# A change to a kernel

A Trainium2 kernel in raw Bass. Each change is traced through the code before it is run; then its result is given, and at the end why.

## The inputs

From the reference program:

~~~python
kernel_name = 'mk_vit_tower_d1_tok_img768_r4_f1c994'
~~~

The reference program's inputs, by name, type and shape:

~~~text
x: float32 [64, 3, 96, 96]
L0_tok_W: float32 [192, 768]
L0_tok_b: float32 [192]
L0_tok_pos_emb: float32 [36, 192]
L0_attn_A_log: float32 [192, 16]
L0_attn_D_param: float32 [192]
L0_attn_W_bc: float32 [192, 32]
L0_attn_W_dt: float32 [192, 48]
L0_attn_W_dtp: float32 [48, 192]
L0_attn_b_dt: float32 [192]
L0_attn_rms_scale: float32 [192]
L0_ffn_Wg: float32 [192, 4]
L0_ffn_bg: float32 [4]
L0_ffn_Wge: float32 [4, 192, 8]
L0_ffn_bge: float32 [4, 8]
L0_ffn_W1: float32 [32, 192, 768]
L0_ffn_b1: float32 [32, 768]
L0_ffn_W2: float32 [32, 768, 192]
L0_ffn_b2: float32 [32, 192]
~~~

## The kernel

This version passes the check below. Parts that the changes do not touch are left out, as marked.

~~~python
from contextlib import ExitStack
import concourse.bass as bass
from concourse import mybir
F32 = mybir.dt.float32
F32R = mybir.dt.float32r
BF16 = mybir.dt.bfloat16
I32 = mybir.dt.int32
ACT = mybir.ActivationFunctionType
ALU = mybir.AluOpType
AX_X = mybir.AxisListType.X
LN2 = 0.6931471805599453
BATCH, CH, IMG, PATCH = 64, 3, 96, 16
HP = IMG // PATCH
WP = IMG // PATCH
SEQ = HP * WP
D = 192
# ... lines 17 to 20 left out
Q = 4
QB = BATCH // Q
QT = QB * SEQ
HT = QT // 2
TP = QB * HP
NCH = FLAT // 128
DB = D // 64
UC = 8
PAD = SEQ + 1
GROUPS, PER = 4, 8
NE = GROUPS * PER
M = 768
MC = M // 128
NR = GROUPS + NE
ROWW = D + NE
# ... lines 36 to 41 left out
MID = 2
DUPS = (("l", 0), ("l", 1), ("u", 0), ("u", 1), ("l", 2), ("u", 2))
WRING = 4
def tower(nc, t, out):
    ctx = ExitStack()
    with ctx:
# ... lines 48 to 51 left out
        rows_dram = nc.dram_tensor("rows_dram", (TOK + BLK, ROWW), F32, kind="Internal").ap()
        acc_dram = nc.dram_tensor("acc_dram", (TOK + BLK, D), F32, kind="Internal").ap()
        ps = ctx.enter_context(nc.psum_tensor("ps", [128, 8, 512], F32))
        ident = sb("ident", [128, 128])
        zero = sb("zero", [128, ROWW])
        iota = sb("iota", [128, 128])
        iota_p = sb("iota_p", [128, 1])
        tok_id = sb("tok_id", [TP, Q * WP])
        pad_id = sb("pad_id", [128, 1])
        carry = sb("carry", [128, NE])
        maskf = sb("maskf", [TP, Q * WP, NE])
        rank = sb("rank", [TP, Q * WP, NE])
# ... lines 64 to 85 left out
        b2 = sb("b2", [NE, D])
# ... lines 87 to 102 left out
        fs = sb("fs", [TP, WP, D])
        hs = sb("hs", [TP, WP, D])
# ... lines 105 to 132 left out
        h2 = hs
        row = sb("row", [TP, WP, ROWW])
# ... lines 135 to 146 left out
        grk = sb("grk", [TP, 2, WP, GROUPS])
        erk = spare(1536, 384).rearrange("p (a w e) -> p a w e", a=2, e=PER)
        gsel = sb("gsel", [TP, WP, GROUPS])
        esel = spare(1920, 192).rearrange("p (w e) -> p w e", e=PER)
        gz = sb("gz", [TP, WP])
        ez = sb("ez", [TP, WP * GROUPS])
        fac = sb("fac", [TP, WP, GROUPS])
        mask = sb("mask", [TP, WP + 1, NE], BF16)
        combt = xt[0:NE, 0]
        names = ("passed", "set_dve", "const_in", "pad_set", "made", "copied", "turned", "x_loaded", "x_split", "patch_t", "patch_c", "emb",
# ... lines 157 to 163 stand in the diff
        block = early.enter_context(nc.Block())
        NCONST = 19
        last_q = Q - 1
        NMADE = 24
        U = DB * UC
        ROUTE = 26
        HTS = HT // SEQ
        def tokens(ap, b=2):
            return ap.rearrange("p (s c) -> p s c", c=PAD)[:, :, 1:PAD]
        def by_block(x):
            return x[:].rearrange("p g (k c) -> p (g k) c", k=DB)
        def y_out(act, q, k):
            act.wait_ge(s["unit_y"], q * U + (k + 1) * UC)
            act.activation(yt[:, k, :].rearrange("p (b n) -> p b n", b=2), ps[0:64, 0:2, 0:HT], ACT.Copy)\
                .then_inc(s["y_c"], 1)
        def turn_tokens(pe, src, done="xn_t"):
            for g in range(WP):
                for kc, p in ((0, 128), (1, 64)):
                    last = pe.transpose(ps[0:p, 2 * kc + g // 3, (g % 3) * TP:(g % 3 + 1) * TP],
                                        src[:, g, 128 * kc:128 * kc + p], ident[0:TP, 0:TP])
            last.then_inc(s[done], 1)
        @block.sync
        def _(sp):
            n = [0]
            def load(dst, src):
                sp.dma_start(dst, src).then_inc(s["const_in"], 16)
                n[0] += 1
            img = t["x"].rearrange("(q b) c (h p) w -> q b h c (p w)", q=Q, h=HP)
# ... lines 192 to 208 left out
            load(b2[:], t["L0_ffn_b2"])
            sp.wait_ge(s["made"], 4)
            load(wdtp[0:RANK, :], t["L0_attn_W_dtp"])
            load(wdtp[64:65, :], t["L0_attn_b_dt"].rearrange("(a d) -> a d", a=1))
            assert n[0] == NCONST, n
            sp.dma_start(rows_dram[TOK:TOK + BLK, :], zero[:]).then_inc(s["pad_set"], 16)
            sp.dma_start(acc_dram[TOK:TOK + BLK, :], zero[:, 0:D]).then_inc(s["pad_set"], 16)
            def images(q):
                for c in range(CH):
                    src = img[q] if isinstance(q, int) else img[bass.ds(q, 1)].rearrange("a b h c n -> (a b) h c n")
                    sp.dma_start(x_in[:, c, :], src[:, :, c, :]).then_inc(s["x_loaded"], 16)
            def results(q):
# ... lines 221 to 233 stand in the diff
            images(1)
            with sp.Fori(0, last_q) as q:
                with sp.If(q < Q - 2):
                    sp.wait_ge(s["x_split"], (q + 2) * CH)
                    sp.sem_inc(s["passed"], 1)
# ... lines 239 to 244 stand in the diff
            def made(ins):
                n[0] += 1
                ins.then_inc(s["made"], 1)
                pool.wait_ge(s["made"], n[0])
            def cut(ap, pattern, base, mult, op=ALU.is_ge, fill=0.0):
                made(pool.affine_select(out=ap, in_=ap, compare_op=op, fill=fill, base=base,
                                        pattern=pattern, channel_multiplier=mult))
            made(pool.memset(zero[:], 0.0))
            made(pool.memset(zt[32:64, :], 0.0))
            made(pool.memset(zt[64:65, :], 1.0))
            made(pool.memset(wdtp[:], 0.0))
            made(pool.memset(ident[:], 0.0))
            cut(ident[:], [[-1, 128]], 0, 1, ALU.not_equal, 1.0)
# ... lines 258 to 274 left out
            cut(upper4[:], [[-1, GROUPS], [1, GROUPS]], -1, 0)
            pool.iota(rank_i[:], [[1, PER]], 0, 0, allow_small_or_imprecise_dtypes=True)
            pool.iota(iota[:], [[1, 128]], 0, 0, allow_small_or_imprecise_dtypes=True)
            pool.iota(iota_p[:], [[0, 1]], 0, 1, allow_small_or_imprecise_dtypes=True)
            pool.iota(pad_id[:], [[0, 1]], TOK + 1, 1, allow_small_or_imprecise_dtypes=True)
            pool.iota(tok_id[:], [[QT, Q], [1, WP]], 1, WP, allow_small_or_imprecise_dtypes=True)
            pool.memset(at[:], 0.0)
            pool.memset(wt[:], 0.0)
            pool.memset(dt_[:], 0.0)
# ... lines 284 to 296 stand in the diff
                def add_shifted(i):
                    pool.wait_ge(s["unit_w"], q * U + i + 1)
                    if i >= 2:
                        pool.wait_ge(s["unit_s"], q * U + i - 1)
                    pool.tensor_tensor(dt_[:, i % 2, 1:], wt[:, i % 2, 1:], wt[:, i % 2, :-1], ALU.add)\
                        .then_inc(s["unit_d"], 1)
                for i in range(U):
                    add_shifted(i)
                    if with_front:
# ... lines 306 to 312 stand in the diff
                units(q, True)
            units(last_q, False)
        @block.scalar
        def _(act):
            for j in range(NCH):
                act.wait_ge(s["turned"], j + 1)
                act.activation(w_t[:, j, :], ps[:, j % 4, 0:D], ACT.Copy).then_inc(s["copied"], 1)
            act.wait_ge(s["turned"], NCH + 1)
            act.wait_ge(s["set_dve"], 1)
            act.activation(abias[:], ps[:, 7, 0:UC * DB], ACT.Identity, bias=cols[:, 0:1], scale=-0.5)\
                .then_inc(s["copied"], 1)
            def split(q):
                act.wait_ge(s["x_loaded"], (q + 1) * 16 * CH)
                if not isinstance(q, int) or q >= 1:
                    act.wait_ge(s["emb"], q * WP)
                act.sem_inc(s["passed"], 1)
                for c in range(CH):
                    act.activation(x_p[:, :, c * PATCH * PATCH:(c + 1) * PATCH * PATCH].rearrange("r g (p v) -> r p g v", p=PATCH),
                                   x_in[:, c, :].rearrange("r (p g v) -> r p g v", p=PATCH, g=WP), ACT.Copy)\
                        .then_inc(s["x_split"], 1)
            def dup_hi(q, i):
                which, k = DUPS[i]
                act.wait_ge(s["dup_pe"], q * 6 + i + 1)
                act.activation({"l": rd, "u": ru}[which][:, k, :].rearrange("p (r b g) -> p b g r", b=2, g=3),
                               ps[:, MID:MID + 2, 0:HT].rearrange("p b (g r) -> p b g r", g=3), ACT.Copy)\
                    .then_inc(s["dup_hi"], 1)
            def front(q, i):
                if i < WP:
                    act.wait_ge(s["patch_t"], q * WP + i + 1)
                    act.activation(xt[:, i % 2].rearrange("p (b j) n -> p b (j n)", b=2), ps[:, MID:MID + 2, 0:HT], ACT.Copy)\
                        .then_inc(s["patch_c"], 1)
                if i == 6:
                    act.wait_ge(s["ln"], q * 3 + 2)
                    act.activation(sd[:], mv[:, :, 1], ACT.Sqrt, bias=cols[0:TP, 1:2]).then_inc(s["ln_act"], 1)
                if i in (9, 10):
                    kc, p = ((0, 128), (1, 64))[i - 9]
                    act.wait_ge(s["xn_t"], q * 2 + kc + 1)
                    act.activation(xnt[0:p, kc, :].rearrange("p (r b g) -> p b g r", b=2, g=3),
                                   ps[0:p, MID:MID + 2, 0:HT].rearrange("p b (g r) -> p b g r", g=3), ACT.Copy)\
                        .then_inc(s["xn_c"], 1)
                if i in (11, 12):
                    j = i - 11
                    act.wait_ge(s["rep_pe"], q * 2 + j + 1)
                    act.activation((next_b, next_c)[j][:].rearrange("p (b n) -> p b n", b=2), ps[:, MID:MID + 2, 0:HT], ACT.Copy)\
                        .then_inc(s["rep_act"], 1)
                if i == 13:
                    act.wait_ge(s["z_pe"], q + 1)
                    act.activation(zt[0:RANK].rearrange("p (b n) -> p b n", b=2), ps[0:RANK, MID:MID + 2, 0:HT], ACT.Copy)\
                        .then_inc(s["z_act"], 1)
                if i in (14, 15):
                    part = dl[:, 0:4, :] if i == 14 else dl[:, 4:6, :]
                    act.wait_ge(s["dt_pe"], q * 2 + i - 13)
                    act.activation(part.rearrange("p (b g) d -> p b (g d)", g=2),
                                   ps[0:TP, MID:MID + (2 if i == 14 else 1), 0:2 * D], ACT.Copy).then_inc(s["soft_act"], 1)
# ... lines 367 to 371 left out
                if i == 16:
                    act.wait_ge(s["soft_act"], q * 5 + 4)
                    act.activation(lg[:], ex[:], ACT.Ln, bias=1.0).then_inc(s["soft_act"], 1)
                if i == 17:
# ... lines 376 to 380 left out
                    act.activation(rs2[:], ss[:], ACT.Sqrt, scale=1.0 / D, bias=cols[0:TP, 2:3]).then_inc(s["rms_act"], 1)
                if i == 18:
                    act.wait_ge(s["rms_dve"], q * 2 + 2)
                    act.activation(th[:], w1m[:], ACT.Tanh, scale=1.0 / HALF, bias=cols[0:TP, 3:4]).then_inc(s["gate_act"], 1)
                if i == 19:
                    act.wait_ge(s["gate_act"], q * 3 + 1)
                    act.activation(two_l[:], by_block(th).unsqueeze(2).to_broadcast(twice), ACT.Ln,
                                   scale=HALF, bias=cen[0:TP, :]).then_inc(s["gate_act"], 1)
                    act.activation(sq[:], th[:], ACT.Sqrt, scale=HALF, bias=cen[0:TP, :]).then_inc(s["gate_act"], 1)
                if i == 20:
                    dup_hi(q, 0)
                if i == 21:
                    dup_hi(q, 1)
                    act.wait_ge(s["u_done"], q + 1)
                    act.activation(two_u[:], by_block(ex).unsqueeze(2).to_broadcast(twice), ACT.Copy).then_inc(s["two"], 1)
                if i == 22:
                    dup_hi(q, 2)
                if i == 23:
                    dup_hi(q, 3)
            def behind(q):
                dup_hi(q, 4)
                act.wait_ge(s["rep_act"], q * 2 + 2)
                if not isinstance(q, int):
                    act.wait_ge(s["unit_c"], q * U)
                act.activation(brep[:], next_b[:], ACT.Copy).then_inc(s["set_rep"], 1)
# ... lines 406 to 413 stand in the diff
                        decay(q, i + 1)
                    if i % UC == 1 and i > UC:
# ... lines 416 to 424 stand in the diff
                    act.wait_ge(s["unit_s"], q * U + i - 1)
                act.activation(tokens(at[:, i % 2]).rearrange("p (b s) c -> p b s c", b=2),
                               ps[:, 4:6, 0:HT].rearrange("p b (s c) -> p b s c", c=SEQ), ACT.Tanh,
                               scale=-0.5, bias=abias[:, i:i + 1]).then_inc(s["unit_a"], 1)
            def back(q):
                act.wait_ge(s["ln2"], q * 3 + 2)
                act.activation(sd[:], mv[:, :, 1], ACT.Sqrt, bias=cols[0:TP, 1:2]).then_inc(s["ln2_act"], 1)
                act.wait_ge(s["x2_t"], q + 1)
                for kc, p in ((0, 128), (1, 64)):
                    last = act.activation(xnt[0:p, kc, :].rearrange("p (b n) -> p b n", b=2),
                                          ps[0:p, 2 * kc:2 * kc + 2, 0:HT], ACT.Copy)
                last.then_inc(s["x2_c"], 1)
# ... lines 437 to 463 stand in the diff
            pe.wait_ge(s["made"], NMADE)
            for j in range(NCH):
                if j >= 4:
                    pe.wait_ge(s["copied"], j - 3)
                for a in range(2):
                    last = pe.transpose(ps[:, j % 4, a * 96:a * 96 + 96], w_in[:, a, j * 128:(j + 1) * 128], ident[0:96, 0:96])
                last.then_inc(s["turned"], 1)
            pe.transpose(ps[:, 7, 0:UC * DB], alog[:], ident[0:UC * DB, 0:UC * DB]).then_inc(s["turned"], 1)
            pe.wait_ge(s["copied"], NCH + 1)
            pe.wait_ge(s["set_dve"], 5)
            def dup(q, i):
                which, k = DUPS[i]
                if i == 0:
# ... lines 477 to 479 left out
                    pe.sem_inc(s["passed"], 1)
                if i == 2:
                    pe.wait_ge(s["two"], q + 1)
                if i > 0:
                    pe.wait_ge(s["dup_lo"], q * 6 + i)
                for g in range(WP):
                    last = pe.transpose(ps[:, MID + g // 3, (g % 3) * TP:(g % 3 + 1) * TP],
                                        {"l": two_l, "u": two_u}[which][:, g * DB + k].rearrange("p a c -> p (a c)"), ident[0:TP, 0:TP])
                last.then_inc(s["dup_pe"], 1)
            def embed(q, g):
                pe.wait_ge(s["patch_c"], q * WP + g + 1)
                for j in range(NCH):
                    last = pe.matmul(ps[0:TP, MID, 0:D], xt[:, g % 2, j, :], w_t[:, j, :], start=(j == 0), stop=(j == NCH - 1))
                last.then_inc(s["emb"], 1)
# ... lines 494 to 500 stand in the diff
                        last = pe.transpose(ps[:, MID + j // 3, (j % 3) * TP:(j % 3 + 1) * TP],
                                            x_p[:, i, j * 128:(j + 1) * 128], ident[0:TP, 0:TP])
                    last.then_inc(s["patch_t"], 1)
                if i == 8:
                    pe.wait_ge(s["xn_done"], q + 1)
                    pe.matmul(ps[0:TP, MID, 0:D], shift[:], xn[:, WP - 1, :], start=True, stop=True, skip_group_check=True)\
                        .then_inc(s["shifted"], 1)
                if i in (9, 10):
                    kc, p = ((0, 128), (1, 64))[i - 9]
# ... lines 510 to 513 left out
                    pe.sem_inc(s["passed"], 1)
                    for g in range(WP):
                        last = pe.transpose(ps[0:p, MID + g // 3, (g % 3) * TP:(g % 3 + 1) * TP],
                                            xn[:, g, 128 * kc:128 * kc + p], ident[0:TP, 0:TP])
                    last.then_inc(s["xn_t"], 1)
                if i in (11, 12):
# ... lines 520 to 524 left out
                    for b in range(2):
                        for kc, p in ((0, 128), (1, 64)):
                            last = pe.matmul(ps[:, MID + b, 0:HT], wrep[0:p, kc, j].rearrange("p a n -> p (a n)"),
                                             xnt[0:p, kc, b * HT:(b + 1) * HT], start=(kc == 0), stop=(kc == 1))
                    last.then_inc(s["rep_pe"], 1)
                if i == 13:
                    pe.wait_ge(s["rep_act"], q * 2 + 2)
                    for b in range(2):
                        for kc, p in ((0, 128), (1, 64)):
                            last = pe.matmul(ps[0:RANK, MID + b, 0:HT], wdt[0:p, kc, :], xnt[0:p, kc, b * HT:(b + 1) * HT],
                                             start=(kc == 0), stop=(kc == 1))
                    last.then_inc(s["z_pe"], 1)
                if i in (14, 15):
# ... lines 538 to 541 left out
                    for g in (range(0, 4) if i == 14 else range(4, WP)):
                        last = pe.matmul(ps[0:TP, MID + g % 4 // 2, (g % 2) * D:(g % 2 + 1) * D],
                                         zt[:].rearrange("p (r g) -> p g r", g=WP)[:, g, :], wdtp[:], start=True, stop=True)
                    last.then_inc(s["dt_pe"], 1)
                if i == 15:
                    for g in range(WP):
                        for kc, p in ((0, 128), (1, 64)):
                            last = pe.matmul(ps[0:TP, MID + 1, g * 32:g * 32 + 32],
# ... lines 550 to 554 left out
            def behind(q):
                dup(q, 4)
                dup(q, 5)
            def units(q, with_front):
                def spread(i):
                    k, c = divmod(i, UC)
                    for src, bank, free, done in ((ru, 6, "unit_w", "unit_ru"), (rd, 4, "unit_a", "unit_rd")):
                        if i >= 1:
                            pe.wait_ge(s[free], q * U + i)
                        for b in range(2):
                            last = pe.matmul(ps[:, bank + b, 0:HT], sel[:, c, :], src[:, k, b * HT:(b + 1) * HT], start=True, stop=True)
                        last.then_inc(s[done], 1)
                def gather_y(i):
                    k, c = divmod(i, UC)
                    pe.wait_ge(s["unit_c"], q * U + i + 1)
                    if c == 0 and k >= 1:
                        pe.wait_ge(s["y_c"], q * DB + k)
                    for b in range(2):
                        last = pe.matmul(ps[0:64, b, 0:HT], red[:, c, :], cs[:, i % 3, b * HT:(b + 1) * HT],
                                         start=(c == 0), stop=(c == UC - 1), skip_group_check=True)
                    last.then_inc(s["unit_y"], 1)
                pe.wait_ge(s["dup_lo"], (q + 1) * 6)
                spread(0)
# ... lines 578 to 593 stand in the diff
                pe.wait_ge(s["unit_a"], (q + 1) * U)
                pe.sem_inc(s["passed"], 1)
                for g in range(WP):
                    for k in range(DB):
# ... lines 598 to 603 stand in the diff
                turn_tokens(pe, row, "x2_t")
                pe.wait_ge(s["x2_c"], q + 1)
                for g in range(WP):
                    for kc, p in ((0, 128), (1, 64)):
                        last = pe.matmul(ps[0:TP, 7, g * NR:(g + 1) * NR], xnt[0:p, kc, g * TP:(g + 1) * TP], wrt[0:p, kc, :],
                                         start=(kc == 0), stop=(kc == 1), skip_group_check=True)
                last.then_inc(s["log_pe"], 1)
                pe.wait_ge(s["route"], q * ROUTE + ROUTE - 2)
                pe.matmul(ps[:, 2, 0:(WP + 1) * NE], tri[:], mask[:].rearrange("p g e -> p (g e)"), start=True, stop=False,
                          skip_group_check=True)
                for g in range(WP):
                    last = pe.matmul(ps[:, 2, (g + 1) * NE:(WP + 1) * NE], ones[:],
# ... lines 616 to 631 stand in the diff
                    embed(0, i)
            behind(0)
            with pe.Fori(0, last_q) as q:
                units(q, True)
# ... lines 636 to 641 stand in the diff
            def setup(ins):
                n[0] += 1
                ins.then_inc(s["set_dve"], 1)
            dve.memset(cols[:, 0:1], 0.5 * LN2)
            dve.memset(cols[:, 1:2], 1e-5)
            dve.memset(cols[:, 2:3], 1e-6)
            dve.memset(cen[:], CEN)
            setup(dve.memset(cols[:, 3:4], -CEN / HALF))
            dve.wait_ge(s["made"], NMADE)
            dve.wait_ge(s["const_in"], 16 * (NCONST))
# ... lines 652 to 656 left out
            setup(dve.tensor_tensor(pos[:].rearrange("p (g d) -> p g d", d=D), pos[:].rearrange("p (g d) -> p g d", d=D),
                                    b_in[:].unsqueeze(1).to_broadcast([TP, WP, D]), ALU.add))
            dve.wait_ge(s["set_dve"], 4)
            setup(dve.memset(cs[:, :, 0:1], 0.0))
            def moments(q, src, steps):
# ... lines 662 to 665 left out
                dve.sem_inc(s["passed"], 1)
# ... lines 667 to 676 left out
            def dup_lo(q, i):
                which, k = DUPS[i]
                dve.wait_ge(s["dup_hi"], q * 6 + i + 1)
                part = {"l": rd, "u": ru}[which][64:128, k, :].rearrange("p (r b g) -> p b g r", b=2, g=3)
                dve.tensor_tensor(part, ps[64:128, MID:MID + 2, 0:HT].rearrange("p b (g r) -> p b g r", g=3), part.bitcast(F32),
                                  ALU.subtract).then_inc(s["dup_lo"], 1)
            def front(q, i):
                if i < WP:
                    dve.wait_ge(s["emb"], q * WP + i + 1)
                    dve.tensor_tensor(h[:, i, :], ps[0:TP, MID, 0:D], pos[:, i * D:(i + 1) * D], ALU.add).then_inc(s["emb_sum"], 1)
# ... lines 687 to 691 left out
                if i == 8:
                    dve.wait_ge(s["xn_done"], q + 1)
                    dve.tensor_tensor(xs[:, 1:, :], xn[:, 1:, :], xn[:, :-1, :], ALU.add)
                    dve.wait_ge(s["shifted"], q + 1)
                    dve.tensor_tensor(xs[:, 0, :], ps[0:TP, MID, 0:D], xn[:, 0, :], ALU.add).then_inc(s["xs_done"], 1)
                if i == 16:
                    dve.wait_ge(s["soft_act"], q * 5 + 4)
                    dve.tensor_scalar(w1m[:], ex[:], 1.0, -1.0, ALU.add, ALU.add).then_inc(s["soft"], 1)
                    dve.wait_ge(s["soft"], q * 2 + 1)
                    dve.tensor_tensor(ab[:], w1m[:], ex[:], ALU.subtract).then_inc(s["soft"], 1)
                if i == 15:
                    dve.wait_ge(s["bc_pe"], q + 1)
                    dve.tensor_copy(bc[:], ps[0:TP, MID + 1, 0:WP * 32].rearrange("p (g n) -> p g n", g=WP)).then_inc(s["bc_dve"], 1)
# ... lines 705 to 707 left out
                    dve.tensor_reduce(cb[:], bcp[:], AX_X, ALU.add).then_inc(s["bc_dve"], 1)
                if i == 17:
                    dve.wait_ge(s["soft_act"], q * 5 + 5)
                    dve.scalar_tensor_tensor(out=dl[:], in0=dl[:], scalar=0.0, in1=lg[:], op0=ALU.max, op1=ALU.add)\
# ... lines 712 to 723 left out
                if i == 20:
                    dup_lo(q, 0)
# ... lines 726 to 729 left out
                if i == 21:
                    dup_lo(q, 1)
                if i == 22:
                    dup_lo(q, 2)
                    dve.wait_ge(s["u_done"], q + 1)
                    dve.wait_ge(s["skip_pool"], q * 2 + 2)
                    dve.sem_inc(s["passed"], 1)
                    for g in range(WP):
                        last = dve.scalar_tensor_tensor(out=fs[:, g, :], in0=ex[:, g, :], scalar=cb[:, g:g + 1], in1=fs[:, g, :],
                                                        op0=ALU.mult, op1=ALU.add)
                    last.then_inc(s["skip"], 1)
                if i == 23:
                    dup_lo(q, 3)
            def behind(q):
                dup_lo(q, 4)
                dup_lo(q, 5)
            def units(q, with_front):
                def inputs(i):
                    dve.wait_ge(s["unit_ru"], q * U + i + 1)
                    if i >= 2:
                        dve.wait_ge(s["unit_d"], q * U + i - 1)
                    dve.tensor_tensor(tokens(wt[:, i % 2]).rearrange("p (b s) c -> p b s c", b=2),
                                      ps[:, 6:8, 0:HT].rearrange("p b (s c) -> p b s c", c=SEQ),
                                      brep[:].rearrange("p (b s c) -> p b s c", b=2, c=SEQ), ALU.mult).then_inc(s["unit_w"], 1)
                def outputs(i):
                    dve.wait_ge(s["unit_s"], q * U + i + 1)
                    if i >= 3:
                        dve.wait_ge(s["unit_y"], q * U + i - 2)
                    dve.tensor_tensor(cs[:, i % 3, :].rearrange("p (s c) -> p s c", c=SEQ), tokens(s_t[:, i % 2]),
                                      crep[:].rearrange("p (s c) -> p s c", c=SEQ), ALU.mult).then_inc(s["unit_c"], 1)
                dve.wait_ge(s["set_rep"], (q + 1) * 2)
                inputs(0)
                for i in range(U):
                    if i + 1 < U:
                        inputs(i + 1)
                    if i >= 1:
                        outputs(i - 1)
                    dve.wait_ge(s["unit_d"], q * U + i + 1)
                    dve.wait_ge(s["unit_a"], q * U + i + 1)
                    dve.tensor_tensor_scan(s_t[:, i % 2, :], dt_[:, i % 2, :], at[:, i % 2, :], 0.0, ALU.add, ALU.mult)\
# ... lines 770 to 779 stand in the diff
                pair = "p (g d) -> p g d"
# ... lines 781 to 788 stand in the diff
                    m[0] += 1
                    ins.then_inc(s["route"], 1)
                    dve.wait_ge(s["route"], q * ROUTE + m[0])
                WG = WP * GROUPS
                dve.wait_ge(s["log_pe"], q + 1)
                logits = ps[0:TP, 7, 0:WP * NR].rearrange("p (g n) -> p g n", g=WP)
                link(dve.tensor_tensor(gl[:], logits[:, :, 0:GROUPS], rbias[:, 0:GROUPS].unsqueeze(1).to_broadcast([TP, WP, GROUPS]), ALU.add))
                link(dve.tensor_tensor(el[:].rearrange("p (w g) e -> p w (g e)", g=GROUPS), logits[:, :, GROUPS:NR],
                                       rbias[:, GROUPS:NR].unsqueeze(1).to_broadcast([TP, WP, NE]), ALU.add))
# ... lines 798 to 801 left out
                for x, cmp, up, rk, selx, w, n_ in ((gl, gcmp[:], upper4, grk, gsel, WP, GROUPS), (el, ecmp, upper, erk, esel, WG, PER)):
                    big = [TP, w, n_, n_]
                    link(dve.tensor_tensor(cmp, x[:].unsqueeze(2).to_broadcast(big), x[:].unsqueeze(3).to_broadcast(big), ALU.is_gt))
                    link(dve.tensor_tensor(cmp.rearrange("p w i j -> p w (i j)"), cmp.rearrange("p w i j -> p w (i j)"),
                                           up[:].rearrange("p i j -> p (i j)").unsqueeze(1).to_broadcast([TP, w, n_ * n_]), ALU.mult))
                    dve.tensor_reduce(rk[:, 0], cmp, AX_X, ALU.add)
                    link(dve.tensor_reduce(rk[:, 1], cmp.rearrange("p w i j -> p w j i"), AX_X, ALU.add))
                    link(dve.tensor_tensor(rk[:, 0], rk[:, 0], rk[:, 1], ALU.subtract))
                    link(dve.tensor_tensor(rk[:, 0], rk[:, 0], rank_i[:, 0:n_].unsqueeze(1).to_broadcast([TP, w, n_]), ALU.add))
                    link(dve.tensor_scalar(selx[:], rk[:, 0], 2.0, None, ALU.is_lt))
                dve.wait_ge(s["route_act"], q + 1)
                dve.tensor_tensor(gp[:], gp[:], gsel[:], ALU.mult)
                link(dve.tensor_tensor(ep[:], ep[:], esel[:], ALU.mult))
                dve.tensor_reduce(gz[:], gp[:], AX_X, ALU.add)
                link(dve.tensor_reduce(ez[:], ep[:], AX_X, ALU.add))
# ... lines 817 to 821 left out
                chosen = maskf[:, bass.ds(q * WP, WP), :]
                dve.tensor_tensor(row[:, :, D:ROWW].rearrange("p w (g e) -> p w g e", g=GROUPS), ep[:].rearrange("p (w g) e -> p w g e", g=GROUPS),
                                  fac[:].unsqueeze(3).to_broadcast([TP, WP, GROUPS, PER]), ALU.mult)
                dve.tensor_tensor(chosen.rearrange("p w (g e) -> p (w g) e", g=GROUPS), esel[:],
                                  gsel[:].rearrange("p w g -> p (w g)").unsqueeze(2).to_broadcast([TP, WG, PER]), ALU.mult)
                link(dve.tensor_tensor(mask[:, 0:WP, :].rearrange("p w (g e) -> p (w g) e", g=GROUPS), esel[:],
                                       gsel[:].rearrange("p w g -> p (w g)").unsqueeze(2).to_broadcast([TP, WG, PER]), ALU.mult))
                assert m[0] == ROUTE - 2, m
                dve.wait_ge(s["cnt_pe"], q + 1)
# ... lines 831 to 851 stand in the diff
        NG = Q * WP
        cnt_i = lb("cnt_i", [128, NE], I32)
        nblk_i = lb("nblk_i", [128, NE], I32)
        nblk = lb("nblk", [128, NE])
        endb = lb("endb", [128, NE])
        first = lb("first", [128, NE])
        key = lb("key", [TP, NG, NE])
        top = lb("top", [TP, NG, 8])
        slot_i = lb("slot_i", [TP, NG, TOPK], I32)
# ... lines 861 to 864 left out
        passed_e = lb("passed_e", [128, NE])
# ... lines 866 to 868 left out
        end_tab = lb("end_tab", [1, NE], I32)
# ... lines 870 to 873 left out
        xg = lb("xg", [128, SETR, ROWW])
# ... lines 875 to 881 left out
        for n_ in ("tab", "oh", "oh_used", "e_t", "ready", "gathered0", "gathered1", "gathered2", "gathered3", "col",
                   "added", "x_t", "x_e", "h_pe", "h_act", "y_pe", "y_dve",
                   "w_in0", "w_in1", "w_in2", "w_in3", "w_ready", "out_done", "b1_one"):
            s[n_] = sem("p2_" + n_)
# ... lines 886 to 890 left out
        def _(sp):
            def load_expert(e, j):
                one = (lambda ap: ap[e]) if isinstance(e, int) else (lambda ap: ap[bass.ds(e, 1)][0])
                w1, w2_, b1 = one(t["L0_ffn_W1"]), one(t["L0_ffn_W2"]), one(t["L0_ffn_b1"])
                sp.dma_start(w1a[:, j, :], w1[0:128, :]).then_inc(w_in_[j], 16)
                sp.dma_start(w1b[0:64, j, :], w1[128:D, :]).then_inc(w_in_[j], 16)
                sp.dma_start(w1b[64:65, j, :], b1.rearrange("(a m) -> a m", a=1)).then_inc(w_in_[j], 16)
                sp.dma_start(w2[:, j, :, :], w2_.rearrange("(c p) d -> p c d", p=128)).then_inc(w_in_[j], 16)
            for e in range(WRING):
                load_expert(e, e)
                if e >= 1:
                    sp.wait_ge(w_in_[e - 1], 64)
                    sp.sem_inc(s["w_ready"], 1)
            sp.wait_ge(s["ready"], 1)
            with sp.Fori(1, NE // WRING) as r:
                for j in range(WRING):
                    end = sp.value_load(end_tab[0:1, bass.ds((r - 1) * WRING + j, 1)], min_val=1, max_val=NBLK)
                    sp.wait_ge(s["y_pe"], end)
                    load_expert(r * WRING + j, j)
                    sp.wait_ge(w_in_[(j - 1) % WRING], 64 * r if j == 0 else 64 * (r + 1))
                    sp.sem_inc(s["w_ready"], 1)
            sp.wait_ge(w_in_[WRING - 1], 64 * (NE // WRING))
            sp.sem_inc(s["w_ready"], 1)
            sp.wait_ge(s["added"], 16 * NBLK)
            sp.dma_start(out.rearrange("b s d -> (b s) d"), acc_dram[0:TOK, :]).then_inc(s["out_done"], 16)
            sp.wait_ge(s["out_done"], 16)
        @block2.gpsimd
        def _(pool):
            def column(ring, t_, j):
                pool.tensor_copy(ring[:, j:j + 1], ix[:, bass.ds(t_, 1)]).then_inc(s["col"], 1)
            def gather(t_, j, cols):
                column(ixg, t_, j)
                pool.wait_ge(s["col"], cols)
                pool.sem_inc(s["passed"], 1)
# ... lines 925 to 929 left out
            with pool.Fori(0, NBLK // SETR) as r:
                for j in range(SETR):
# ... lines 932 to 936 left out
                    pool.sem_inc(s["passed"], 1)
                    pool.indirect_dma_start(acc_dram, bass.IndirectOffsetOnAxis(ixs[:, j:j + 1], 0), ys[:, j % 2, :], None,
                                            compute_op=ALU.add).then_inc(s["added"], 16)
                    gather(r * SETR + j + SETR, j, (r * SETR + j + 1) * 2 + SETR)
                pool.wait_ge(s["added"], (r + 1) * SETR * 16)
                pool.sem_inc(s["passed"], 1)
# ... lines 943 to 952 left out
        def _(act):
            act.wait_ge(s["b1_one"], 1)
            def x_out(t_, j):
# ... lines 956 to 958 left out
                act.activation(xa[:, j, :], ps[:, 5 * j, 0:BLK], ACT.Copy)
                act.activation(xb[0:64, j, :], ps[0:64, 5 * j, BLK:2 * BLK], ACT.Copy).then_inc(s["x_e"], 1)
# ... lines 961 to 975 left out
        def _(pe):
            pe.wait_ge(s["e_t"], 1)
            pe.transpose(ps[0:1, 1, 0:128], e_col[:], ident[:]).then_inc(s["e_t"], 1)
# ... lines 979 to 985 left out
            def turn_x(t_, j):
# ... lines 987 to 992 left out
                pe.sem_inc(s["passed"], 1)
                pe.transpose(ps[:, 5 * (j % 2), 0:BLK], xg[:, j, 0:128], ident[:])
                pe.transpose(ps[0:64, 5 * (j % 2), BLK:2 * BLK], xg[:, j, 128:D], ident[:]).then_inc(s["x_t"], 1)
# ... lines 996 to 1006 left out
            def at_place(place, layer, b, x):
                with pe.If(place < 2):
                    with pe.If(place < 1):
# ... lines 1010 to 1012 left out
                with pe.Else():
                    with pe.If(place < 3):
# ... lines 1015 to 1018 left out
            def step(t_, j):
# ... lines 1020 to 1022 left out
                if not fixed or t_ < NBLK:
                    e = pe.value_load(e_tab[0:1, bass.ds(t_, 1)], min_val=0, max_val=NE - 1)
# ... lines 1025 to 1030 left out
                    pe.sem_inc(s["passed"], 1)
# ... lines 1032 to 1034 left out
                if not fixed or t_ >= 1:
# ... lines 1036 to 1042 left out
                    pe.sem_inc(s["passed"], 1)
# ... lines 1044 to 1046 left out
        def _(dve):
# ... lines 1048 to 1053 left out
            link(dve.tensor_scalar(cnt_i[:], carry[:], float(BLK - 1), None, ALU.add))
# ... lines 1055 to 1057 left out
            link(dve.tensor_tensor_scan(endb[:], nblk[:], zero[:, 0:NE], 0.0, ALU.add, ALU.add))
            link(dve.tensor_tensor(first[:], endb[:], nblk[:], ALU.subtract))
            link(dve.tensor_scalar(first[:], first[:], float(BLK), 1.0, ALU.mult, ALU.add))
            link(dve.tensor_scalar(passed_e[:], endb[:], iota_p[:, 0:1], None, ALU.is_le))
            link(dve.tensor_reduce(e_col[:], passed_e[:], AX_X, ALU.add))
            dve.tensor_scalar(e_col[:], e_col[:], float(NE - 1), None, ALU.min).then_inc(s["e_t"], 1)
            dve.tensor_copy(end_tab[:], endb[0:1, :])
            link(dve.tensor_tensor(key[:], rank[:], first[0:TP].unsqueeze(1).to_broadcast([TP, NG, NE]), ALU.add))
# ... lines 1066 to 1069 left out
            link(dve.tensor_scalar(slot_i[:], top[:, :, 0:TOPK], -1.0, None, ALU.add))
# ... lines 1071 to 1087 left out
            dve.tensor_scalar(ix[:, NBLK:], zero[:, 0:SETR], 0.0, pad_id[:, 0:1], ALU.mult, ALU.add)
            link(dve.scalar_tensor_tensor(out=empty[:], in0=ps[:, 0, 0:NBLK], scalar=-1.0, in1=empty[:], op0=ALU.add, op1=ALU.add))
            link(dve.tensor_scalar(ix[:, NBLK:], zero[:, 0:SETR], pad_id[:, 0:1], -1.0, ALU.add, ALU.add))
            dve.tensor_copy(ix[:, 0:NBLK], empty[:]).then_inc(s["ready"], 1)
            def step(t_, j):
                fixed = isinstance(t_, int)
                if not fixed or t_ >= 1:
                    e = dve.value_load(e_tab[0:1, bass.ds(t_ - 1, 1)], min_val=0, max_val=NE - 1)
# ... lines 1096 to 1119 left out
~~~

## The check

Each version is built for the chip and then run in the instruction-level simulator with its race detector on. The run must end, and the outputs must be finite and agree with the reference within bounds. A version can fail by a data race, a semaphore race, a deadlock, NaN or inf, wrong values, a read of memory that it has not written, or a refusal by the build. The simulator fills memory that was never written with NaN and refuses most reads of bytes that still belong to an earlier tile.

## Change 1, to the kernel above

~~~diff
--- before.py
+++ after.py
@@ -157,7 +157,7 @@
                  "emb_sum", "ln", "ln_act", "xn_done", "shifted", "xs_done", "xn_t", "xn_c", "rep_pe", "rep_act", "set_rep",
                  "z_pe", "z_act", "bc_pe", "bc_dve", "dt_pe", "soft_act", "soft", "dl_done", "rms_act",
                  "rms_dve", "gate_act", "u_done", "two", "dup_pe", "dup_hi", "dup_lo", "unit_rd", "unit_ru", "unit_a",
-                 "unit_w", "unit_d", "unit_s", "unit_c", "unit_y", "y_c", "y_t", "skip_pool", "skip", "set_next", "res",
+                 "unit_w", "unit_d", "unit_s", "unit_c", "unit_y", "y_c", "y_t", "skip_pool", "skip", "set_next", "res", "bias_a", "b2_a", "b2_b",
                  "ln2", "ln2_act", "x2_done", "x2_t", "x2_c", "log_pe", "route", "route_act", "cnt_pe",
                  "comb_t", "comb_c", "b2_pe", "stored", "quarter_done")
         s = {n: sem(n) for n in names}
@@ -221,13 +221,9 @@
                 sp.wait_ge(s["route"], (q + 1) * ROUTE)
                 sp.dma_start(rows_dram[bass.ds(q * QT, QT), :].rearrange("(p g) c -> p g c", p=TP), row[:])\
                     .then_inc(s["stored"], 16)
-                sp.wait_ge(s["res"], (q + 1) * 6)
+                sp.wait_ge(s["res"], (q + 1) * 4)
                 sp.dma_start(acc_dram[bass.ds(q * QT, QT), :].rearrange("(p g) c -> p g c", p=TP), h2[:])\
                     .then_inc(s["stored"], 16)
-                sp.wait_ge(s["stored"], (q + 1) * 32)
-                sp.sem_inc(s["quarter_done"], 1)
-                sp.wait_ge(s["quarter_done"], (q + 1) * 5)
-                sp.sem_inc(s["passed"], 1)
             sp.wait_ge(s["turned"], NCH)
             images(0)
             sp.wait_ge(s["x_split"], CH)
@@ -239,6 +235,8 @@
                     images((q + 2) & (Q - 1))
                 results(q)
             results(last_q)
+            sp.wait_ge(s["stored"], 32 * Q)
+            sp.sem_inc(s["passed"], 1)
         @block.gpsimd
         def _(pool):
             n = [0]
@@ -284,13 +282,13 @@
             made(pool.memset(carry[:], 0.0))
             assert n[0] == NMADE, n
             def front(q, i):
-                if i == 10:
+                if i == 14:
                     pool.wait_ge(s["xn_done"], q + 1)
                     if not isinstance(q, int):
                         pool.wait_ge(s["set_next"], q)
                     pool.tensor_tensor(fs[:], xn[:], dpar[:].unsqueeze(1).to_broadcast([TP, WP, D]), ALU.mult)\
                         .then_inc(s["skip_pool"], 1)
-                if i == 11:
+                if i == 15:
                     pool.wait_ge(s["skip_pool"], q * 2 + 1)
                     pool.tensor_tensor(fs[:], fs[:], h[:], ALU.add).then_inc(s["skip_pool"], 1)
             def units(q, with_front):
@@ -306,7 +304,7 @@
                         front(q + 1, i)
                 pool.wait_ge(s["unit_d"], (q + 1) * U)
                 pool.sem_inc(s["quarter_done"], 1)
-                pool.wait_ge(s["quarter_done"], (q + 1) * 5)
+                pool.wait_ge(s["quarter_done"], (q + 1) * 4)
             for i in range(U):
                 front(0, i)
             with pool.Fori(0, last_q) as q:
@@ -406,8 +404,6 @@
                 act.activation(crep[:], next_c[:], ACT.Copy).then_inc(s["set_rep"], 1)
                 dup_hi(q, 5)
             def units(q, with_front):
-                act.wait_ge(s["skip"], q + 1)
-                act.activation(hs[:], fs[:], ACT.Copy).then_inc(s["set_next"], 1)
                 decay(q, 0)
                 for i in range(U):
                     if i + 1 < U:
@@ -416,9 +412,22 @@
                         y_out(act, q, i // UC - 1)
                     if with_front:
                         front(q + 1, i)
+                    if i == 6:
+                        with act.If(q > 0):
+                            weights_out(q - 1)
+                    if i == 12:
+                        with act.If(q > 0):
+                            act.wait_ge(s["stored"], q * 32)
+                            act.sem_inc(s["passed"], 1)
+                        act.wait_ge(s["skip"], q + 1)
+                        act.activation(hs[:], fs[:], ACT.Copy).then_inc(s["set_next"], 1)
                 y_out(act, q, DB - 1)
                 if with_front:
                     behind(q + 1)
+            def weights_out(q):
+                act.wait_ge(s["comb_t"], q + 1)
+                act.activation(combt[:].rearrange("e (b g) r -> e b (g r)", b=2), ps[0:NE, MID:MID + 2, 0:HT], ACT.Copy)\
+                    .then_inc(s["comb_c"], 1)
             def decay(q, i):
                 act.wait_ge(s["unit_rd"], q * U + i + 1)
                 if i >= 2:
@@ -437,27 +446,25 @@
                 act.wait_ge(s["route"], q * ROUTE + 6)
                 act.activation(gp[:], gs[:], ACT.Exp)
                 act.activation(ep[:], es[:], ACT.Exp).then_inc(s["route_act"], 1)
-                act.wait_ge(s["comb_t"], q + 1)
-                act.activation(combt[:].rearrange("e (b g) r -> e b (g r)", b=2), ps[0:NE, 0:2, 0:HT], ACT.Copy)\
-                    .then_inc(s["comb_c"], 1)
-                act.wait_ge(s["comb_c"], q + 1)
+                act.wait_ge(s["route_act"], q + 1)
                 act.sem_inc(s["quarter_done"], 1)
             twice = [TP, WP * DB, 2, 64]
             split(0)
-            for i in range(WP):
+            for i in range(U):
                 front(0, i)
-            split(1)
-            for i in range(WP, U):
-                front(0, i)
+                if i == 16:
+                    split(1)
             behind(0)
             with act.Fori(0, last_q) as q:
                 units(q, True)
                 with act.If(q < Q - 2):
                     split(q + 2)
                 back(q)
-                act.wait_ge(s["quarter_done"], (q + 1) * 5)
+                act.wait_ge(s["quarter_done"], (q + 1) * 4)
             units(last_q, False)
             back(last_q)
+            act.wait_ge(s["quarter_done"], Q * 4)
+            weights_out(last_q)
         @block.tensor
         def _(pe):
             pe.wait_ge(s["const_in"], 16 * (NCONST))
@@ -494,7 +501,7 @@
             def front(q, i):
                 if i == 0:
                     pe.wait_ge(s["x_split"], (q + 1) * CH)
-                if 1 <= i < WP:
+                if 1 <= i <= WP:
                     pe.wait_ge(s["emb_sum"], q * WP + i)
                 if i < WP:
                     for j in range(NCH):
@@ -578,16 +585,38 @@
                 for i in range(U):
                     if i + 1 < U:
                         spread(i + 1)
+                    if 8 <= i <= 9:
+                        with pe.If(q > 0):
+                            if i == 8:
+                                bias(q - 1, 2)
+                            else:
+                                pe.wait_ge(s["res"], q * 4)
+                                pe.sem_inc(s["passed"], 1)
                     if with_front:
                         front(q + 1, i)
                     if i >= 2:
                         gather_y(i - 2)
                     if with_front and i < WP:
                         embed(q + 1, i)
+                    if 6 <= i <= 7:
+                        with pe.If(q > 0):
+                            bias(q - 1, i - 6)
                 gather_y(U - 2)
                 gather_y(U - 1)
-                if with_front:
-                    behind(q + 1)
+            def bias(q, part):
+                if part == 0:
+                    for g in range(WP):
+                        last = pe.transpose(ps[0:NE, MID + g // 3, (g % 3) * TP:(g % 3 + 1) * TP], row[:, g, D:ROWW], ident[0:TP, 0:TP])
+                    last.then_inc(s["comb_t"], 1)
+                else:
+                    if part == 1:
+                        pe.wait_ge(s["comb_c"], q + 1)
+                    else:
+                        pe.wait_ge(s["bias_a"], q + 1)
+                    for g in (range(0, 4) if part == 1 else range(4, WP)):
+                        bank = MID + g // 2 if part == 1 else MID + 1
+                        last = pe.matmul(ps[0:TP, bank, (g % 2) * D:(g % 2 + 1) * D], combt[:, g, :], b2[:], start=True, stop=True)
+                    last.then_inc(s[("b2_a", "b2_b")[part - 1]], 1)
             def back(q, with_front):
                 pe.wait_ge(s["y_c"], (q + 1) * DB)
                 pe.wait_ge(s["unit_w"], (q + 1) * U)
@@ -598,6 +627,8 @@
                         last = pe.transpose(ps[0:TP, 4 + g // 2, (g % 2) * D + 64 * k:(g % 2) * D + 64 * k + 64],
                                             yt[:, k, :].rearrange("p (r g) -> p g r", g=WP)[:, g, :], ident[0:64, 0:64])
                 last.then_inc(s["y_t"], 1)
+                if with_front:
+                    behind(q + 1)
                 pe.wait_ge(s["x2_done"], q + 1)
                 if with_front:
                     pe.wait_ge(s["dup_lo"], (q + 2) * 6)
@@ -616,16 +647,9 @@
                                      mask[:, g, :].unsqueeze(1).to_broadcast([TP, WP - g, NE]), start=False, stop=(g == WP - 1),
                                      skip_group_check=True)
                 last.then_inc(s["cnt_pe"], 1)
-                for g in range(WP):
-                    last = pe.transpose(ps[0:NE, g // 3, (g % 3) * TP:(g % 3 + 1) * TP], row[:, g, D:ROWW], ident[0:TP, 0:TP])
-                last.then_inc(s["comb_t"], 1)
-                pe.wait_ge(s["comb_c"], q + 1)
-                for g in range(WP):
-                    last = pe.matmul(ps[0:TP, 4 + g // 2, (g % 2) * D:(g % 2 + 1) * D], combt[:, g, :], b2[:], start=True, stop=True)
-                last.then_inc(s["b2_pe"], 1)
-                pe.wait_ge(s["b2_pe"], q + 1)
+                pe.wait_ge(s["cnt_pe"], q + 1)
                 pe.sem_inc(s["quarter_done"], 1)
-                pe.wait_ge(s["quarter_done"], (q + 1) * 5)
+                pe.wait_ge(s["quarter_done"], (q + 1) * 4)
             for i in range(U):
                 front(0, i)
                 if i < WP:
@@ -636,6 +660,8 @@
                 back(q, True)
             units(last_q, False)
             back(last_q, False)
+            for part in range(3):
+                bias(last_q, part)
         @block.vector
         def _(dve):
             n = [0]
@@ -770,10 +796,16 @@
                         .then_inc(s["unit_s"], 1)
                     if with_front:
                         front(q + 1, i)
+                    if i in (7, 8):
+                        with dve.If(q > 0):
+                            bias(q - 1, i - 7)
                 outputs(U - 1)
-                if with_front:
-                    behind(q + 1)
-            def back(q):
+            def bias(q, part):
+                dve.wait_ge(s[("b2_a", "b2_b")[part]], q + 1)
+                g, b, n_ = ((0, MID, 2), (4, MID + 1, 1))[part]
+                mine = h2[:, g:g + 2 * n_, :].rearrange("p (b g) d -> p b (g d)", g=2)
+                dve.tensor_tensor(mine, ps[0:TP, b:b + n_, 0:2 * D], mine, ALU.add).then_inc(s[("bias_a", "res")[part]], 1)
+            def back(q, with_front):
                 dve.wait_ge(s["set_next"], q + 1)
                 dve.wait_ge(s["y_t"], q + 1)
                 dve.sem_inc(s["passed"], 1)
@@ -781,8 +813,12 @@
                 for j in range(3):
                     dve.tensor_tensor(h2[:, 2 * j:2 * j + 2, :], ps[0:TP, 4 + j, 0:2 * D].rearrange(pair, g=2),
                                       h2[:, 2 * j:2 * j + 2, :], ALU.add).then_inc(s["res"], 1)
-                dve.wait_ge(s["res"], q * 6 + 3)
+                if with_front:
+                    dup_lo(q + 1, 4)
+                dve.wait_ge(s["res"], q * 4 + 3)
                 moments(q, h2, "ln2")
+                if with_front:
+                    dup_lo(q + 1, 5)
                 norm(q, h2, row, "ln2", "ln2_act", "x2_done")
                 m = [0]
                 def link(ins):
@@ -831,21 +867,18 @@
                 link(dve.tensor_tensor(rank[:, bass.ds(q * WP, WP), :], ps[0:TP, 2, 0:WP * NE].rearrange("p (w e) -> p w e", w=WP),
                                        carry[0:TP].unsqueeze(1).to_broadcast([TP, WP, NE]), ALU.add))
                 link(dve.tensor_tensor(carry[:], carry[:], ps[:, 2, WP * NE:(WP + 1) * NE], ALU.add))
-                dve.wait_ge(s["b2_pe"], q + 1)
-                for j in range(3):
-                    dve.tensor_tensor(h2[:, 2 * j:2 * j + 2, :], h2[:, 2 * j:2 * j + 2, :],
-                                      ps[0:TP, 4 + j, 0:2 * D].rearrange(pair, g=2), ALU.add).then_inc(s["res"], 1)
-                dve.wait_ge(s["res"], (q + 1) * 6)
                 dve.sem_inc(s["quarter_done"], 1)
-                dve.wait_ge(s["quarter_done"], (q + 1) * 5)
+                dve.wait_ge(s["quarter_done"], (q + 1) * 4)
             for i in range(U):
                 front(0, i)
             behind(0)
             with dve.Fori(0, last_q) as q:
                 units(q, True)
-                back(q)
+                back(q, True)
             units(last_q, False)
-            back(last_q)
+            back(last_q, False)
+            for part in range(2):
+                bias(last_q, part)
         early.close()
         def lb(name, shape, dt=F32):
             return ctx.enter_context(nc.sbuf_tensor(name, shape, dt))
~~~

### Trace

1. Hunks in order.
 - names: adds bias_a, b2_a, b2_b.
 - sync results: res threshold 6 per quarter becomes 4; the stored wait and the quarter_done part go. After results(last_q) comes a wait for stored 32*Q.
 - pool: front work moves from i 10/11 to 14/15; quarter_done counts 4.
 - scalar units: the copy fs to hs moves to i == 12 behind stored; weights_out(q-1) at i == 6 reads banks 2 and 3 into combt. Back waits route_act. split(1) moves to front 16. A tail weights_out(last_q) is added.
 - tensor: emb_sum wait also at i == 6; bias parts at i = 6, 7, 8, a res wait at 9; behind(q+1) goes into back; b2 work leaves back; tail bias.
 - vector: bias at i = 7, 8; dup_lo 4 and 5 go into back; res base q*4; tail bias.

2. quarter_done. Increments per quarter: pool, act, pe, dve, so 4, against waits `(q + 1) * 4`. All four wait before going on, so values 4, 8, 12, 16 hold no early increment. Act in the last quarter waits Q*4 = 16 after back; the other three wait 16 inside their own code. The count is consistent.

3. res. Back(q) gives 3 and bias(q, 1) gives 1. Before back(0) it is 0; moments waits 3; bias(0,1) in units(1) makes 4. Back(1) makes 7 = 1*4+3; finally 12+4 = 16. Sync waits 4, 8, 12, 16. Does 4 also cover bias part 0, which increments bias_a? Part 0 -> bias_a -> PE part 2 -> b2_b -> DVE part 1 -> res. A chain of waits covers it.

4. stored without a per-quarter wait. Two DMAs share it, and the Trainium skill (DMA: Bandwidth & Descriptors) warns that a later DMA's increments can fill an earlier threshold. Act waits `stored, q * 32`. Could row DMA q be in flight then? It needs route (q+1)*26, produced in back(q), which waits `set_next, q + 1`, incremented only after that stored wait. For q = 1: only 32 can exist. Final wait 128 is the full total. No ambiguity.

5. row and hs reuse. DMA of row and h2 for quarter q must finish before back(q+1) writes row and before act writes hs in units(q+1). Act waits 32(q+1) at i == 12 there, then writes hs; DVE back(q+1) waits set_next q+2. Both are covered. PE reads row in bias(q,0) at i = 6; comb_t -> comb_c -> b2_a and so on reach DVE before back.

6. fs. Written by pool at i = 14 of units(q) as front(q+1), which waits set_next q+1, given by the hs copy at i = 12. DVE adds into fs at 22 after skip_pool. Act's `skip, q + 1` was met by front(q,22). No overlap. Are xn and h still intact at 14/15? The rewrites are the next embedding of h and the norm behind it, in the following quarter, after DVE has waited skip_pool. Lines 367-371, 376-380, 705-707 and 712-723 are left out, and nothing printed overwrites xn or h in between.

7. PSUM banks 2 and 3, units(1), i = 5 to 10. embed(2,5) writes bank 2, DVE reads it, emb_sum 18. PE front(2,6) now waits `q * WP + i` = 2*6+6 = 18, so bias(0,0) transposes into free banks. Act waits comb_t 1, reads both, comb_c 1. PE i = 7 waits comb_c, writes g 0..3 into banks 2,2,3,3. DVE i = 7 waits b2_a, reads, bias_a 1. PE i = 8 waits bias_a, writes g 4,5 into bank 3, then front 8 writes the shift into bank 2, whose reader finished. DVE i = 8 reads bank 2 after shifted, bank 3 after b2_b. PE i = 9 waits res 4 before the transposes over both banks. With q = 0 the Ifs are skipped and emb_sum protects bank 2. Closed by the `res` wait.

8. The same banks without front, units(3). The last users are, in bank 3, the x2 transposes and Act's copy, and in bank 2 the count matmul and its DVE readers, in back(2), all before quarter_done 12. Clear.

9. combt = xt[0:NE, 0]. Does weights_out overwrite weights of embed(q+1,4), which reads slot 0? Act waits comb_t, issued on PE after embed 5, and the TensorE page states that matmuls complete in program order. Its readers are parts 1 and 2. The next write of slot 0 is front(q+2,0), after PE's patch_t of the next quarter. Any other name over xt would be in lines left out; none is printed.

10. Cycle search at i = 6..9 with q = 1. DVE i = 7 inputs(8) needs spread(8), issued by PE at i = 7 before bias part 1. PE's gather_y(5) needs outputs(5) from DVE i = 6. Act decay(7) is ahead of weights_out. PE spread(9) needs inputs(8) and decay(8), both ahead of any bias wait. DVE outputs(7) needs gather_y(5), done at PE i = 7. PE's res wait at 9 needs DVE i = 8, whose shifted comes from PE i = 8. No cycle.

11. Act i = 12 waits stored 32q. Sync must be in results(q-1): before it, images(q+1) needs x_split (q+1)*3, given by split(q). Split(q+1), at the end of units(q-1), needs images(q+1), issued after results(q-2), whose res arrives at i = 8 of units(q-1). Earlier than needed. In the prologue split(1) at 16 needs images(1) and emb 6; PE's front(1,0) comes later.

12. Moved dups. Act behind(q+1) waits dup_pe for dup 4, now issued in PE back after y_t; y_t needs y_c 3(q+1), which y_out gives before behind. DVE does three adds, dup_lo 4, moments, dup_lo 5; PE dup 5 waits dup_lo 4. Norm needs ln2_act from act back, after behind and split, neither of which waits on norm. Turn_tokens still waits `dup_lo, (q + 2) * 6` before writing banks 2 and 3. DVE reads y in banks 4 to 6 meanwhile; no bank is shared. rd and ru block k = 2 are overwritten after dup_pe, hence after spread(23).

13. The unit_c wait in behind, (q+1)*24, is met by outputs(23) before DVE enters back, so brep and crep are free.

14. Shapes: part 0 is [96, 2, 384] on both sides; part 1 is h2[:, 4:6] as [96, 1, 384] against bank 3 columns 0:384. Fp32, one PSUM input, matmul output of 192 columns. Legal.

15. Tail: PE bias(3,0) after quarter_done 16; act weights_out after 16; DVE waits b2_a 4, b2_b 4; res 16; sync stores, stored 128. The printed names come to about 100 semaphores over both phases, below the 256 on the core, of which some are reserved.

16. `If(q > 0)` is reached with q = 3 as a Python integer in units(last_q, False), so the condition is a plain True. Whether the builder takes that is not shown; the printed If conditions in this phase are on loop registers. The Trainium skill does not say. It remains a doubt, not a finding.

17. Weighing: no printed line gives a fault. The riskiest new access is the hs copy at i = 12 over the previous quarter's results, closed by `act.wait_ge(s["stored"], q * 32)`; next, bank 3 at i = 8/9, closed by the res wait. The remaining doubts are the constant condition and aliases in unprinted lines. The forecast is a pass.

Verdict before the run: it passes the check (chance of passing: 77 in 100).

### Result

The version passed the check.

## Why change 1 passed

A near version failed with a data race:

~~~text
PsumBankConflict: PSUM bank conflict (core 0): PE WRITE(ps) and the earlier DVE READ(ps) both use PSUM bank 2, partitions 0-31, and nothing orders them: the earlier instruction is DVE instruction #297 and engine PE is only synchronized with DVE instructions through #296.
Prior Instruction I-2299 : DVE TensorTensor wait:S[b2_a]>=R[DVE_DVE___fori_2139_i_snap_2142] out=[dt.float32@hs_set:[[1152, 96], [1, 768]]] in=[dt.float32@ps_set+1024:[[4096, 96], [512, 2], [1, 384]], dt.float32@hs_set:[[1152, 96], [1, 768]]] op=AluOpType.add  update:S[bias_a]++1
[cut]
~~~

From that version to this one:

~~~diff
--- before.py
+++ after.py
@@ -586,4 +586,11 @@
                     if i + 1 < U:
                         spread(i + 1)
+                    if 8 <= i <= 9:
+                        with pe.If(q > 0):
+                            if i == 8:
+                                bias(q - 1, 2)
+                            else:
+                                pe.wait_ge(s["res"], q * 4)
+                                pe.sem_inc(s["passed"], 1)
                     if with_front:
                         front(q + 1, i)
@@ -592,5 +599,5 @@
                     if with_front and i < WP:
                         embed(q + 1, i)
-                    if 6 <= i <= 8:
+                    if 6 <= i <= 7:
                         with pe.If(q > 0):
                             bias(q - 1, i - 6)
~~~

The weak place is PSUM banks `MID` and `MID + 1` (2 and 3), which the delayed bias work shares with the front of the next quarter. `dve.tensor_tensor(mine, ps[0:TP, b:b + n_, 0:2 * D], mine, ALU.add)` with part 0 reads both banks and raises `bias_a`. At i == 8, `front(q + 1, 8)` writes bank 2 with the `shift` matmul. Here `bias(q - 1, 2)` comes first on PE, and its `pe.wait_ge(s["bias_a"], q + 1)` orders that read before the write. At i == 9, `pe.wait_ge(s["res"], q * 4)` holds the transposes into both banks until the part 1 read is done.

The near version ran all three parts after `front` under `if 6 <= i <= 8`, and had no `res` wait at 9. Its message names DVE #297, which waits on `b2_a` and updates `bias_a`: the part 0 read. PE was synchronized only through #296. The PE write is not identified; it is likely the `shift` matmul. A second conflict at i == 9 is not run separately.

The rule comes from the message, and the Trainium skill's PSUM page agrees: two engines must be kept apart on one bank and 32-partition quadrant.

On a chip. No chip run of this version is shown, and a pass in the simulator leaves that open.

The trace in hindsight. The forecast was right. Step 7 decided it, with both waits and both banks. Step 10 has two false statements. "DVE outputs(7) needs gather_y(5)": the wait `q * U + i - 2` is q*24 + 5, met by gather_y(4), which PE issues at i = 6. "both ahead of any bias wait": decay(8) is issued at Act i = 7, after `weights_out` at i = 6 has waited for `comb_t`; no cycle follows, since PE raises `comb_t` at its own i = 6. The pass settles step 16's doubt: the build takes `If` with q = 3 as a Python integer. Step 6 and step 9 leaned in part on left-out lines for `xn`, `h` and other names over `xt`; the run raised nothing there.

To carry over. When deferred work borrows PSUM banks inside another stage's loop, check at each trip that the borrowing engine's last read is waited for before the host stage's next write to that bank, including where the wait sits relative to that write in the same trip.
